# A change to a kernel

A Trainium2 kernel in raw Bass. Each change is traced through the code before it is run; then its result is given, and at the end why.

## The inputs

From the reference program:

~~~python
kernel_name = 'mk_adaln_ffn_d2_seqx_r8_0a114b'
~~~

The reference program's inputs, by name, type and shape:

~~~text
x: float32 [32, 32, 256]
cond_2048: float32 [32, 256]
L0_cond_b: float32 [256]
L0_ffn_attn_norm_w: float32 [256]
L0_ffn_q_w: float32 [2048, 256]
L0_ffn_k_w: float32 [512, 256]
L0_ffn_v_w: float32 [512, 256]
L0_ffn_o_w: float32 [256, 2048]
L0_ffn_q_norm_w: float32 [128]
L0_ffn_k_norm_w: float32 [128]
L0_ffn_ffn_norm_w: float32 [256]
L0_ffn_gate_w: float32 [8, 256]
L0_ffn_wg: float32 [8, 176, 256]
L0_ffn_wu: float32 [8, 176, 256]
L0_ffn_wd: float32 [8, 256, 176]
L1_cond_ada_w: float32 [256, 1536]
L1_cond_ada_b: float32 [1536]
L1_cond_qkv_w: float32 [256, 6144]
L1_cond_qkv_b: float32 [6144]
L1_cond_out_w: float32 [2048, 256]
L1_cond_out_b: float32 [256]
L1_cond_ffn_w1: float32 [256, 1024]
L1_cond_ffn_b1: float32 [1024]
L1_cond_ffn_w2: float32 [1024, 256]
L1_cond_ffn_b2: float32 [256]
L1_ffn_A: float32 [8, 64, 256]
L1_ffn_B: float32 [8, 256, 64]
L1_ffn_Wr: float32 [8, 256]
L1_ffn_br: float32 [8]
~~~

## The kernel

This version passes the check below. Parts that the changes do not touch are left out, as marked.

~~~python
from contextlib import ExitStack
import numpy as np
import concourse.bass as bass
from concourse import mybir
ALU = mybir.AluOpType
ACT = mybir.ActivationFunctionType
F32 = mybir.dt.float32
U32 = mybir.dt.uint32
F32R = mybir.dt.float32r
AX_X = mybir.AxisListType.X
P = 128
D = 256
DH = 128
DK = D // P
BATCH, SEQ = 32, 32
TOK = BATCH * SEQ
TILES = TOK // P
BT = P // SEQ
HQ, HKV = 16, 4
REP = HQ // HKV
BANK = 512
# ... lines 22 to 31 left out
MM = MLP // P
RANK = 64
ER = NE * RANK
MR = ER // P
# ... lines 36 to 41 left out
SS = 3
# ... lines 43 to 55 left out
def build_program(nc, x_tok, x_T, cond_T, cols, consts, rope_w, w_qkv0, w_o0, w_gate0, w_moe, w_ada,
                  w_attn1, w_ffn1, w_lora, w_r, out):
    with ExitStack() as ctx:
        def sb(name, shape, dt=F32):
            return ctx.enter_context(nc.sbuf_tensor(name, shape, dt))
        def sem(name):
            return ctx.enter_context(nc.semaphore(name))
# ... lines 63 to 73 left out
        hid = sb("hid", [P, TILES, D])
# ... lines 75 to 82 left out
        bd = sb("bd", [P, 2, 16, BT, SEQ])
# ... lines 84 to 100 left out
        ps = ctx.enter_context(nc.psum_tensor("ps", [P, 8, BANK], F32))
# ... lines 102 to 113 left out
        attnT4 = attnT.rearrange("p (h b q) -> p h b q", h=HQ, b=BT)
        ropew = sm_e[:].rearrange("p h k -> p (h k)").rearrange("p (i d) -> p i d", i=4)
        wada = bd[:].rearrange("p r a b c -> p (r a b c)")[:, 0:DK * 6 * D].rearrange("p (m n) -> p m n", m=DK)
        def carve(sizes):
            at, found = 0, []
            for n in sizes:
                found.append(work[:, at:at + n])
                at += n
            assert at <= 9728, at
            return found
        NQK = QKV0 - BANK
        NR = 5
        PAIR = 2
        shifts = work[:, 0:P * DK * SEQ // 4]
        toep = work[:, P * DK * SEQ // 4:3 * P * DK * SEQ // 4].rearrange("p (i m s l) -> p i m s l", i=SEQ, m=DK, s=PAIR)
# ... lines 129 to 133 left out
        block_mask = scratch[:, 3 * SEQ:5 * SEQ].rearrange("p (s l) -> p s l", s=PAIR)
        raw_, qr, kn, r2, qkT, v0_ = carve([NR * BANK, NQK, BANK, BANK, NQK, 2 * BANK])
        raw = raw_.rearrange("p (r n) -> p r n", r=NR)
# ... lines 137 to 151 left out
        z2 = kT1.rearrange("p (t n) -> p t n", t=TILES)
        g32 = v1_[:, 0:2 * BANK].rearrange("p (r n) -> p r n", r=2)
        hmk = v1_[:, 3 * BANK:6 * BANK].rearrange("p (r n) -> p r n", r=3)
        cb1 = work[:, 0:4 * TOK].rearrange("p (r n) -> p r n", r=MR)
        h1 = bd[:].rearrange("p r a b c -> p (r a b c)").rearrange("p (r n) -> p r n", n=BANK)
        selT = work[:, 4 * TOK + 6 * BANK:5 * TOK + 6 * BANK]
        w_hi2 = w_hi[:].rearrange("p s k n -> p (s k) n")
        w_lo2 = w_lo[:].rearrange("p s k n -> p (s k) n")
        hid_hi, hid_lo = w_hi2[:, 8:10, :], w_lo2[:, 8:10, :]
        down_hi, down_lo = (w[:, 10:12, :].rearrange("p a b -> p (a b)")[:, 0:SS * D].rearrange("p (r n) -> p r n", r=SS)
                            for w in (w_hi2, w_lo2))
        def flat(ap):
            return ap.rearrange("p a b -> p (a b)")
        def f32(ap):
            return ap.bitcast(F32)
        def batches(ap, n):
            return ap.rearrange("p (b l) -> p b l", b=n)
        def over(ap, n):
            return ap.unsqueeze(len(ap.shape)).broadcast_to([*ap.shape, n])
        def rep4(ap, n):
            return ap.unsqueeze(1).broadcast_to([ap.shape[0], n, *ap.shape[1:]])
# ... lines 173 to 179 stand in the diff
        ld_late = [sem(f"ld_late{i}") for i in range(NPROJ - RAWS)]
        ld_ada = sem("ld_ada")
        ld_small = sem("ld_small")
        ld_xtok = sem("ld_xtok")
        ld_o0 = sem("ld_o0")
        ld_slice = [sem(f"ld_slice{i}") for i in range(SS)]
        st_comb = sem("st_comb")
        ld_cb = [sem(f"ld_cb{i}") for i in range(SS)]
        ld_cb_second = [sem(f"ld_cb_second{i}") for i in range(SS)]
        ld_cb1 = [sem(f"ld_cb1_{i}") for i in range(CHUNKS * MR)]
        ld_tail = sem("ld_tail")
        stored = sem("stored")
        s_out1 = sem("out1")
        s_proj1 = sem("proj1")
        s_piece_lo = sem("piece_lo")
        s_o0_head = sem("o0_head")
        s_combT_ready = sem("combT_ready")
        s_hm_ready = sem("hm_ready")
        s_hm_used = sem("hm_used")
        s_slice_lo = sem("slice_lo")
        s_hmk_used = sem("hmk_used")
# ... lines 201 to 214 left out
        s_ada_mm = sem("ada_mm")
        s_bd_zero = sem("bd_zero")
# ... lines 217 to 223 left out
        s_y_act = sem("y_act")
        s_y_dve = sem("y_dve")
# ... lines 226 to 228 left out
        s_proj0 = sem("proj0")
        s_pv0 = sem("pv0")
        s_v0_ready = sem("v0_ready")
        s_raw_ready = sem("raw_ready")
# ... lines 233 to 278 left out
        s_h2_ready = sem("h2_ready")
        s_hn_ready = sem("hn_ready")
        s_glog = sem("glog")
        s_comb = sem("comb")
        s_x1_ready = sem("x1_ready")
        s_z_ready = sem("z_ready")
        s_xn1_ready = sem("xn1_ready")
        s_pv1_lo = sem("pv1_lo")
        s_acc1 = sem("acc1")
        s_x2_ready = sem("x2_ready")
        s_z2_ready = sem("z2_ready")
        s_z2T = sem("z2T")
        s_xn3_ready = sem("xn3_ready")
        s_bd1 = sem("bd1")
        s_ghi = sem("ghi")
        s_x4_ready = sem("x4_ready")
        s_x4_split = sem("x4_split")
        s_rlog = sem("rlog")
        s_wsel = sem("wsel")
        s_hmk_ready = sem("hmk_ready")
        block = ctx.enter_context(nc.Block())
# ... lines 300 to 305 stand in the diff
        PIECES = (0, 0, 4, 4, 8, 12, 12, 16)
        LAST_UNIT = (1, 3, 4, 6)
        NP1 = 4 * GROUPS + 4
        C0_DONE = 6
        NM = CHUNKS * MI
        NF = CHUNKS * MM
        NL = CHUNKS * MR
        HD = DH // 2
        MOE = ([(m, c) for c in range(CHUNKS) for m in range(SS)]
               + [(m, c) for m in range(SS, MI - 2) for c in range(CHUNKS)]
               + [(m, c) for c in range(CHUNKS) for m in range(MI - 2, MI)])
        UNIT = {mc: n for n, mc in enumerate(MOE)}
        EARLY = TILES - 1
        PIECE_TURNS = (9, 11, 13, 15)
        def up_turn(f):
            return UNIT[f - SS, CHUNKS - 1] + 1
        def down_turn(f):
            return UNIT[f - SS, CHUNKS - 1] + 3
        Z_BEHIND = (4, 6, 8, 10)
        FFN = [(m, c) for c in range(CHUNKS) for m in range(MM)]
        SLICE_SLOT = (2, 4, 5, 0)
        HIDDEN = (6, 7, 2, 3)
        Z2_BANK = (6, 7, 3, 6, 6, 7, 6, 7)
        X2_BEHIND = (7, 8, 9, 10)
        Z2_BEHIND = (11,)
        def up_bank(n):
            return 3 - n % 2 if n < MM else 4 + n % 4
        def x2s_at(t):
            return hid[:, t, :] if t < CT else x2s[:, t, :]
        def z2_at(t):
            return hid[:, CT + t, :] if t < CT else z2[:, t, :]
        LORA = [(m, c) for c in range(CHUNKS) for m in (0, 3, 1, 2)]
        def parts_of(n, f):
            if MI <= n < MI + MM:
                slot = SLICE_SLOT[f // 2]
                return tuple(w[:, slot, f % 2, :].rearrange("p (a b) -> p a b", b=P) for w in (w_hi, w_lo))
            return strm_hi[:, f % SS], strm_lo[:, f % SS]
# ... lines 343 to 351 stand in the diff
        def piece_free(i):
            j, s = divmod(i - WSLOTS, 4)
            u = LAST_UNIT[j]
            return (s_out1, 4 * (u + 1)) if s == 3 else (s_proj1, 12 * u + 4 * (s + 1))
        @block.sync
        def _(sp):
# ... lines 358 to 363 stand in the diff
            sp.dma_start(ropew, rope_w).then_inc(ld_small, 16)
            sp.dma_start(gate_w[:], w_gate0).then_inc(ld_small, 16)
            sp.dma_start(r_w[:], w_r).then_inc(ld_small, 16)
            sp.dma_start(cond[:], cond_T).then_inc(ld_ada, 16)
            sp.dma_start(wada, w_ada).then_inc(ld_ada, 16)
            sp.wait_ge(s_piece_lo, NPROJ)
            sp.dma_start(wo0, w_o0).then_inc(ld_o0, 16)
            sp.dma_start(xres[:], x_tok).then_inc(ld_xtok, 16)
            for f in range(SS):
                sp.dma_start(raw_t[:, f, :], w_moe[f]).then_inc(ld_slice[f], 16)
            def spread(dst, layer, m, width, done_sem, s=slice(0, TOK)):
                lo, at = m * P, 0
                parts = []
                while at < P:
                    e = (lo + at) // width
                    n = min(P - at, (e + 1) * width - lo - at)
                    parts.append((e, at, n))
                    at += n
                if len(parts) == 1:
                    e, at, n = parts[0]
                    parts = [(e, 0, n // 2), (e, n // 2, n - n // 2)]
                for e, at, n in parts:
                    sp.dma_start(dst[at:at + n, :], comb_dram[layer, e:e + 1, s].broadcast_to([n, s.stop - s.start])).then_inc(done_sem, 16)
# ... lines 387 to 437 left out
        def _(pool):
            G = nc.gpsimd
# ... lines 440 to 444 left out
            def inv_root(dst, src, n, scale, eps, done_sem):
                link(G.tensor_scalar(dst, src, scale, eps, ALU.mult, ALU.add))
                G.tensor_tensor(dst, dst, half[:, 0:n], ALU.pow).then_inc(done_sem, 1)
            def piece_lo(i, raw, slot):
                pool.wait_ge(s_piece_hi, i + 1)
                G.tensor_tensor(flat(w_lo[:, slot]), raw, flat(f32(w_hi[:, slot])),
                                ALU.subtract).then_inc(s_piece_lo, 1)
            def slice_lo(n, f, parts, last=True):
                pool.wait_ge(s_slice_hi, n + 1)
                hi, lo = parts_of(n, f)
                ins = G.tensor_tensor(flat(lo[:, 0:parts, :]), raw_t[:, f % SS, 0:parts * P],
# ... lines 456 to 458 left out
            link(G.memset(half[:], -0.5))
            pool.wait_ge(s_toep, BT)
            for i in range(NPROJ):
                piece_lo(i, raw0(i), i)
            def stats0(t):
                pool.wait_ge(s_squares, (4 * QK + 1) * t + 1)
                inv_root(stat[:, 8 + t:9 + t], stat[:, t:t + 1], 1, 1.0 / D, 1e-6, s_yrstd)
                r = stat[:, 8 + t:9 + t]
                pool.wait_ge(s_yrstd, t + 1)
                for a, n in ((0, HKV), (HKV, HQ)):
                    pool.wait_ge(s_squares, (4 * QK + 1) * t + 1 + HKV if a == 0 else (4 * QK + 1) * (t + 1))
                    if t >= 2:
                        pool.wait_ge(s_s0_taken, t - 1)
                        pool.wait_ge(s_roped, QK * (t - 1))
                    dst = nrt[:, t % 2, a:a + n]
                    link(G.tensor_scalar(dst, ssq[:, t % 2, a:a + n], r, r, ALU.mult, ALU.mult))
                    link(G.tensor_scalar(dst, dst, 1.0 / DH, 1e-6, ALU.mult, ALU.add))
                    link(G.tensor_tensor(dst, dst, half[:, 0:n], ALU.pow))
                    G.tensor_scalar(nrm[:, t % 2, a:a + n], dst, r, 1.0 if a == 0 else DH ** -0.5,
                                    ALU.mult, ALU.mult).then_inc(s_nrm_ready, 1)
            def rstd_h(t):
                pool.wait_ge(s_hsq, t + 1)
                inv_root(stat[:, 24 + t:25 + t], stat[:, 16 + t:17 + t], 1, 1.0 / D, 1e-6, s_frstd)
            for t in range(TILES):
# ... lines 483 to 491 stand in the diff
                G.tensor_tensor(act_lo[:, :, s], h2[:, :, s], f32(act_hi[:, :, s]),
                                ALU.subtract).then_inc(s_h2_ready, 1)
            def up_lo(f):
                slice_lo(f, f, 4)
            def down_part_lo(f):
                pool.wait_ge(s_down_hi, f + 1)
                G.tensor_tensor(down_lo[:, f % SS, :], raw_t[:, f % SS, 2 * D:3 * D], f32(down_hi[:, f % SS, :]),
                                ALU.subtract).then_inc(s_down_lo, 1)
            rstd_h(EARLY - 1)
            h2_lo(0)
            h2_lo(1)
            up_lo(0)
            down_part_lo(0)
            for t in range(2, EARLY):
                h2_lo(t)
            for f in range(1, SS):
                up_lo(f)
# ... lines 509 to 514 stand in the diff
                        up_lo(f)
                    if n == down_turn(f):
                        down_part_lo(f)
                if n in PIECE_TURNS:
                    i = PIECE_TURNS.index(n)
                    piece_lo(NPROJ + i, raw_p[:, i % RAWS, :], i)
            def mod_lo(n, t, src, done_sem):
                pool.wait_ge(s_mod_hi, n + 1)
                G.tensor_tensor(act_lo[:, :, t * P:(t + 1) * P], src.rearrange("p (m n) -> p m n", m=DK),
                                f32(act_hi[:, :, t * P:(t + 1) * P]), ALU.subtract).then_inc(done_sem, 1)
            for c in range(CHUNKS):
                for t in range(c * CT, (c + 1) * CT + 2):
                    if t < (c + 1) * CT:
                        pool.wait_ge(s_lnst, t + 1)
                        inv_root(stat[:, 32 + t:33 + t], bst[:, t, 7:8], 1, 1.0, 1e-6, s_lrstd)
                    if t >= c * CT + 2:
                        mod_lo(t - 2, t - 2, mt[:, t % 2, :], s_xn1_ready)
            for i in range(RAWS, NP1 - 1):
                piece_lo(NPROJ + i, raw_p[:, i % RAWS, :], i % WSLOTS)
            for c in range(CHUNKS):
                for t in range(c * CT, (c + 1) * CT):
# ... lines 536 to 547 left out
            G.tensor_tensor(flat(strm_lo[:, MM % SS, 2:4, :]), raw_t[:, 0, 2 * D:3 * D],
                            flat(f32(strm_hi[:, MM % SS, 2:4, :])), ALU.subtract).then_inc(s_slice_lo, 1)
            for m in (1, 2):
                slice_lo(MI + MM + m + 1, MM + m, 2)
        @block.scalar
        def _(act):
            A = nc.scalar.activation
            squares = [0]
            def square(src, n, total):
                if squares[0] >= 3:
                    act.wait_ge(s_squares, squares[0] - 2)
                A(junk[:, squares[0] % 3, 0:n], src, ACT.Square, accum_out=total).then_inc(s_squares, 1)
                squares[0] += 1
            def piece_hi(i, raw_slot, slot):
                act.wait_ge(ld_piece[raw_slot], 16 * ((i - NPROJ) // RAWS + 2))
                A(flat(w_hi[:, slot]), raw_p[:, raw_slot, :], ACT.Copy).then_inc(s_piece_hi, 1)
            def slice_hi(n, f, parts, last=True):
                uses = f // SS + 1 if n < MI else (MI - 1 - f % SS) // SS + 1 + f // SS + 1
                act.wait_ge(ld_slice[f % SS], 16 * uses)
                ins = A(flat(parts_of(n, f)[0][:, 0:parts, :]), raw_t[:, f % SS, 0:parts * P], ACT.Copy)
                if last:
                    ins.then_inc(s_slice_hi, 1)
# ... lines 570 to 589 stand in the diff
                    A(act_hi[:, m, t * P:(t + 1) * P], ps[:, Y_BANK, m * P:(m + 1) * P], ACT.Copy,
                      scale=c_("anw", m)).then_inc(s_yhi, 1)
            def square_y(t):
                square(hid[:, t, :], D, stat[:, t:t + 1])
            def exp0(t):
                act.wait_ge(s_s0_shifted, t + 1)
                A(sm_e[:], sm_s[:], ACT.Exp).then_inc(s_e0, 1)
            def take_proj(t, k):
                n = NPROJ * t + k
                act.wait_ge(s_proj0, n + 1)
                src = ps[:, k % 4, :]
                if k == NPROJ - 1:
                    act.wait_ge(s_yrstd, t + 1)
                    if t >= 2:
                        act.wait_ge(s_pv0, 4 * (t - 1))
                    A(v0[:, t % 2, :], src, ACT.Copy, scale=stat[:, 8 + t:9 + t]).then_inc(s_v0_ready, 1)
                    return
                if t >= 2:
# ... lines 608 to 614 stand in the diff
                for h in range(4):
                    square(src[:, h * DH:(h + 1) * DH], DH, ssq[:, t % 2, at + h:at + h + 1])
            def take_qkT(t):
                if t >= 1:
                    act.wait_ge(s_s0, t)
                for k in range(QK):
# ... lines 621 to 627 stand in the diff
            def square_h(t):
                act.wait_ge(s_hid_attn, t + 1)
                A(hn[:, t, :], hid[:, t, :], ACT.Square, accum_out=stat[:, 16 + t:17 + t]).then_inc(s_hsq, 1)
            def norm_h(t):
                act.wait_ge(s_frstd, t + 1)
                A(hn[:, t, :], hid[:, t, :], ACT.Copy, scale=stat[:, 24 + t:25 + t]).then_inc(s_hn_ready, 1)
            def h2_hi(t):
                s = slice(t * P, (t + 1) * P)
                act.wait_ge(s_h2_f32, t + 1)
                A(act_hi[:, :, s], h2[:, :, s], ACT.Copy).then_inc(s_h2_hi, 1)
            def route_exp(g, count):
                act.wait_ge(s_gsh, count)
                A(rt[:, 2, g], rt[:, 1, g], ACT.Exp).then_inc(s_gexp, 1)
            def take_pv0(t):
                if t >= 1:
                    act.wait_ge(s_o0_head, HQ * t)
                for b in range(BT):
                    act.wait_ge(s_pv0, BT * t + b + 1)
                    A(attnT4[:, :, b, :], ps[:, 4 + b, :].rearrange("p (h q) -> p h q", h=HQ),
                      ACT.Copy).then_inc(s_pv0_copied, 1)
            for i in range(3):
                piece0_hi(i)
            act.wait_ge(ld_cols, 16)
            act.wait_ge(s_conv_mm, 1)
            take_conv(Y_FIRST)
            take_y(0)
# ... lines 654 to 660 stand in the diff
                if s == TILES:
                    square_h(EARLY - 1)
                    norm_h(EARLY - 2)
                    exp0(s - 1)
                    norm_h(EARLY - 1)
                    h2_hi(0)
                    h2_hi(1)
                    act.wait_ge(s_proj0, NPROJ * TILES)
                    slice_hi(0, 0, 4)
                    down_part_hi(0)
                if s < TILES:
                    for k in range(1, 3):
                        take_proj(s, k)
                if 1 <= s < TILES:
                    take_pv0(s - 1)
                if s < TILES:
                    for k in range(3, NPROJ):
                        take_proj(s, k)
                    take_qkT(s)
                if 2 <= s < TILES:
                    square_h(s - 2)
# ... lines 682 to 691 left out
            def hidden_hi(n):
# ... lines 693 to 695 left out
                A(hid_hi[:, n % 2, :], hm[:, n % 3, :], ACT.Copy).then_inc(s_hm_hi, 1)
            def gate(n):
# ... lines 698 to 700 left out
                A(sg[:, n % 2, :], ps[:, 4 + 2 * (n % 2), :], ACT.Silu).then_inc(s_sg_ready, 1)
            def take_combT(c):
                act.wait_ge(s_combT_psum, CT * (c + 1))
                A(cmbT[0:NE, c * BANK:(c + 1) * BANK], ps[0:NE, 2 + c, :], ACT.Copy).then_inc(s_combT_ready, 1)
# ... lines 705 to 729 left out
            def take_x1(t):
                act.wait_ge(s_zT, t + 1)
                src = ps[:, 6 + t % 2, 0:D].rearrange("p (m n) -> p m n", m=DK)
                A(xT[:, :, t * P:(t + 1) * P], src, ACT.Copy).then_inc(s_xT1_copied, 1)
            def mod_hi(n, t, src):
                act.wait_ge(s_mod, n + 1)
                A(act_hi[:, :, t * P:(t + 1) * P], src.rearrange("p (m n) -> p m n", m=DK),
                  ACT.Copy).then_inc(s_mod_hi, 1)
            def take_x2(t):
                act.wait_ge(s_x2T, t + 1)
                A(x2s_at(t), ps[:, (2 if t < CT else 4) + t % 2, 0:D], ACT.Copy).then_inc(s_x2s_copied, 1)
            def mod2_hi(t):
                mod_hi(TILES + t, t, mt2[:, t % 4, :])
            def take_proj1(u):
                j = UNITS[u][0]
                for k in range(12):
# ... lines 746 to 759 left out
                    if k < 8:
                        if k == 0 and u >= 1:
                            act.wait_ge(s_s1, u)
                        dst, b = (qT1, "bq") if k < 4 else (kT1, "bk")
                        h = k % 4
                        A(dst[:, h * BANK:(h + 1) * BANK], src, ACT.Identity,
                          bias=c_(b, 4 * j + h)).then_inc(s_q1_copied, 1)
                    else:
                        if k == 8 and u >= 2:
                            act.wait_ge(s_pv1, 4 * (u - 1))
                        A(v1[:, u % 2, k - 8, :], src, ACT.Copy).then_inc(s_q1_copied, 1)
                if u == 0:
                    mod_hi(TILES - 1, TILES - 1, mt[:, 1, :])
            def take_pv1(u, heads):
                for h in heads:
# ... lines 775 to 778 left out
                    A(flat(strm_hi[:, n % SS]), ps[:, 4 + n % 2, :], ACT.Identity,
# ... lines 780 to 788 left out
            def last_piece():
                i = NP1 - 1
                used_sem, count = piece_free(i)
                act.wait_ge(used_sem, count)
                piece_hi(NPROJ + i, i % RAWS, i % WSLOTS)
            TAKEN = ((), (6, 7, 8), (9,), (10, 11, 12), (13, 14, 15), (16, 17), (18,), ())
            for u in range(U):
# ... lines 796 to 807 left out
                A(sm_e[:], sm_s[:], ACT.Exp, scale=DH ** -0.5).then_inc(s_e1, 1)
                if u >= 1:
                    take_pv1(u - 1, (2, 3))
                for i in TAKEN[u]:
                    used_sem, count = piece_free(i)
                    act.wait_ge(used_sem, count)
                    piece_hi(NPROJ + i, i % RAWS, i % WSLOTS)
            def gelu(n):
# ... lines 816 to 819 left out
                A(g32[:, n % 2, :], ps[:, up_bank(n), :], ACT.Gelu, bias=c_("b1", m)).then_inc(s_gelu, 1)
            def hidden1_hi(n):
# ... lines 822 to 828 left out
                A(w_hi2[:, HIDDEN[n % 4], :], g32[:, n % 2, :], ACT.Copy).then_inc(s_ghi, 1)
# ... lines 830 to 832 left out
            A(junk[:, 0, 0:1], half[:, 0:1], ACT.Gelu)
# ... lines 834 to 857 left out
            A(flat(strm_hi[:, MM % SS, 2:4, :]), raw_t[:, 0, 2 * D:3 * D], ACT.Copy).then_inc(s_slice_hi, 1)
            def x4_hi(c):
                s = slice(c * BANK, (c + 1) * BANK)
                for m in range(DK):
                    act.wait_ge(s_x4_ready, DK * c + m + 1)
                    A(act_hi[:, m, s], xT[:, m, s], ACT.Copy).then_inc(s_x4_hi, 1)
            def router_exp(c):
                act.wait_ge(s_rsh, c + 1)
                A(rt[:, 2, c * CT:(c + 1) * CT], rt[:, 1, c * CT:(c + 1) * CT], ACT.Exp).then_inc(s_rexp, 1)
            def take_ups(first, end):
                for n in range(first, end):
                    act.wait_ge(s_lora_up, n + 1)
                    A(h1[:, n, :], ps[:, 4 + n % 4, :], ACT.Copy).then_inc(s_up_copied, 1)
            def take_selT(c):
                act.wait_ge(s_selT_psum, CT * (c + 1))
                A(selT[0:NE, c * BANK:(c + 1) * BANK], ps[0:NE, c, :], ACT.Copy).then_inc(s_selT_ready, 1)
# ... lines 874 to 883 left out
            take_ups(2, MR)
            take_selT(0)
            router_exp(1)
            take_ups(MR, NL)
            take_selT(1)
        @block.vector
        def _(dve):
            done = [0]
            V = nc.vector
            def link(ins):
                done[0] += 1
                ins.then_inc(s_dve_chain, 1)
                dve.wait_ge(s_dve_chain, done[0])
            dve.wait_ge(ld_consts, 16)
            link(V.transpose(edge[:, 0, :], k_("causal")))
            V.tensor_scalar(edge[:, 1, :], edge[:, 0, :], 0.0, None, ALU.is_ge)
            link(V.tensor_reduce(side, ident.rearrange("p (g r) -> p g r", g=4), AX_X, ALU.add))
            link(V.tensor_tensor(odd, side[:, 0:PAIR], side[:, PAIR:2 * PAIR], ALU.add))
            link(V.tensor_tensor(block_mask, rep(edge[:, 1, :], PAIR), over(odd, SEQ), ALU.mult))
            dve.wait_ge(ld_x, 16)
            for m in range(DK):
# ... lines 905 to 923 stand in the diff
                for m in range(DK):
                    V.scalar_tensor_tensor(act_lo[:, m, s], ps[:, Y_BANK, m * P:(m + 1) * P], c_("anw", m),
                                           f32(act_hi[:, m, s]), ALU.mult, ALU.subtract).then_inc(s_ylo, 1)
# ... lines 927 to 933 stand in the diff
                                ALU.mult).then_inc(s_tables_ready, 1)
            dve.wait_ge(s_tables_ready, 4)
            V.tensor_copy(ident_r[:], ident).then_inc(s_mask_ready, 1)
            V.tensor_copy(causal_r[:], k_("causal")).then_inc(s_mask_ready, 1)
            def rope(t):
                for k in range(QK):
                    m = QK * t + k
                    at = (k + 1) % QK
                    dve.wait_ge(s_raw_ready, QK * t + at + 1)
                    src = raw[:, at, :]
                    i = 0
                    if k == 0 and t >= 1:
                        dve.wait_ge(s_qkT_in_psum, QK * t)
                    if k == QK - 1:
                        dve.wait_ge(s_nrm_ready, 2 * t + 1)
                        link(V.tensor_tensor(kn.rearrange("p (h d) -> p h d", h=4), src.rearrange("p (h d) -> p h d", h=4),
                                             over(nrm[:, t % 2, 0:HKV], DH), ALU.mult))
                        src = kn
                        i = 2
                    s4 = src.rearrange("p (h d) -> p h d", h=4)
                    q4 = qr[:, k * BANK:(k + 1) * BANK].rearrange("p (h d) -> p h d", h=4)
# ... lines 955 to 966 left out
            def softmax0_tail(t):
                softmax_ratio(s_e0, t + 1)
                if t >= 1:
                    dve.wait_ge(s_pv0, BT * t)
                V.transpose(flat(pT[:]), flat(sm_e[:])).then_inc(s_bd0, 1)
            def softmax1_tail(u):
# ... lines 973 to 975 left out
                for b in range(BT):
                    rows = slice(SEQ * b, SEQ * (b + 1))
                    V.transpose(bd[rows, u % 2, :, b, :], sm_e[rows]).then_inc(s_bd1, 1)
# ... lines 979 to 991 left out
            def add_h(t):
                dve.wait_ge(s_o0_head, HQ * (t + 1))
                dve.wait_ge(s_squares, (4 * QK + 1) * t + 1)
                V.tensor_tensor(hid[:, t, :], ps[:, 7, 0:D], hid[:, t, :], ALU.add).then_inc(s_hid_attn, 1)
            for s in range(TILES):
# ... lines 997 to 1000 left out
                if s == 0:
                    dve.wait_ge(s_ada_mm, 1)
# ... lines 1003 to 1036 left out
            def one_hot(dst, k, g=slice(0, TILES)):
                return V.tensor_tensor(dst, rep(k_("iota"), g.stop - g.start), over(rt[:, 5, g, k], NE), ALU.is_equal)
            def route0(g, count):
# ... lines 1040 to 1042 left out
                dve.wait_ge(s_gexp, count)
# ... lines 1044 to 1084 left out
            def residual1(a):
# ... lines 1086 to 1088 left out
                link(V.tensor_tensor(hid[:, t2, :], ps[:, a, :].rearrange("p (b n) -> p b n", b=2), hid[:, t2, :], ALU.add))
                V.tensor_tensor(xres[:, t2, :], xres[:, t2, :], hid[:, t2, :], ALU.add).then_inc(s_x1_ready, 1)
# ... lines 1091 to 1093 left out
            def ln_apply(dst, src, t, r, done_sem):
                V.tensor_scalar(dst, src, bst[:, t, 6:7], stat[:, r + t:r + t + 1], ALU.subtract,
                                ALU.mult).then_inc(done_sem, 1)
            def modulate(src, n, t, dst, ring, scale, shift, done_sem):
                four = "p (m b l) -> p m b l"
                b4 = slice(BT * t, BT * (t + 1))
                m4 = dst.rearrange(four, m=DK, b=BT)
                if t >= ring:
                    dve.wait_ge(done_sem, t - ring + 1)
                link(V.tensor_tensor(m4, src.rearrange(four, m=DK, b=BT),
                                     over(ada[:, scale * DK:(scale + 1) * DK, b4], SEQ), ALU.mult))
                V.tensor_tensor(m4, m4, over(ada[:, shift * DK:(shift + 1) * DK, b4], SEQ), ALU.add).then_inc(s_mod, 1)
            def ln1(tiles):
                a = tiles[0]
# ... lines 1108 to 1134 left out
            def add_out(u):
                j, c = UNITS[u]
                dve.wait_ge(s_out1, 4 * (u + 1))
                for m in range(DK):
                    dst, src = yT[:, m, c * BANK:(c + 1) * BANK], ps[:, 6 + m, :]
                    if j == 0:
                        ins = V.tensor_copy(dst, src)
                    else:
                        ins = V.tensor_tensor(dst, src, dst, ALU.add)
# ... lines 1144 to 1167 left out
            for u in range(U):
# ... lines 1169 to 1178 left out
                if u == 0:
                    dve.wait_ge(s_bd_zero, 1)
# ... lines 1181 to 1269 left out
        def _(pe):
# ... lines 1271 to 1273 left out
            def split_mm(dst, terms, start=True, stop=True, **flags):
                for i, (ah, al, bh, bl) in enumerate(terms):
                    mm(dst, ah, bh, start=start and i == 0, stop=False, **flags)
                    mm(dst, ah, bl, start=False, stop=False, **flags)
                    last = mm(dst, al, bh, start=False, stop=stop and i == len(terms) - 1, **flags)
                return last
            pe.wait_ge(ld_consts, 16)
            pe.wait_ge(ld_cols, 16)
            flags = dict(skip_group_check=True)
            for m in range(DK):
                for g in range(PAIR):
                    for r in range(2):
                        at = r * BANK // 2
                        for q in range(2 * PAIR):
                            c, s = divmod(q, PAIR)
                            pick = ident.rearrange("p (g s i c) -> p g s c i", g=PAIR, s=PAIR, c=2)[:, g, s, c]
                            dst = ps[SEQ * q:SEQ * (q + 1), 4 + PAIR * m + g, at:at + BANK // 2]
                            mm(dst.rearrange("p (i b) -> p i b", b=BATCH), c_("convb", m).broadcast_to([P, SEQ]),
                               over(pick[:, r * 8:(r + 1) * 8], BATCH), start=(r == 0), stop=False, **flags)
            pe.wait_ge(s_xturn, DK * CHUNKS)
            for i in range(SEQ):
                if i % (SEQ // 4) == 0:
                    pe.wait_ge(s_toep, 4 * i // SEQ + 1)
                c = i % 2
                for m in range(DK):
                    for g in range(PAIR):
                        rows = slice(2 * SEQ * g, 2 * SEQ * (g + 1))
                        at = i // 2 * BATCH
                        last = mm(ps[2 * SEQ * c:2 * SEQ * (c + 1), 4 + PAIR * m + g, at:at + BATCH],
                                  toep[rows, i, m].rearrange("p s l -> p (s l)"), xpos[rows, m, :, i],
# ... lines 1304 to 1311 stand in the diff
            def turn_y(t):
                conv_taken(1 if t < Y_FIRST.stop else 2)
                if t >= 1:
                    pe.wait_ge(s_qkT_copied, QK * (t - 1) + 2)
                for m in range(DK):
                    last = nc.tensor.transpose(ps[:, Y_BANK, m * P:(m + 1) * P], hid[:, t, m * P:(m + 1) * P], ident)
                last.then_inc(s_ytok_T, 1)
            def proj(t, ks):
                for k in ks:
                    if t == 0:
                        pe.wait_ge(s_piece_lo, k + 1)
                    if k == 0:
                        pe.wait_ge(s_ylo, DK * (t + 1))
                    if k >= 4:
                        pe.wait_ge(s_squares, (4 * QK + 1) * t + 1 + 4 * (k - 3))
                    split_mm(ps[:, k % 4, :],
                             [(act_hi[:, m, tokens(t)], act_lo[:, m, tokens(t)], w_hi[:, k, m, :], w_lo[:, k, m, :])
                              for m in range(DK)]).then_inc(s_proj0, 1)
            def turn_qk(t, ks):
                for k in ks:
                    f = QK * t + k
                    pe.wait_ge(s_roped, f + 1)
                    if k < 3:
                        pe.wait_ge(s_squares, (4 * QK + 1) * t + 1 + 4 * (k + 3))
                    elif k == 3:
                        pe.wait_ge(s_v0_ready, t + 1)
                    else:
                        pe.wait_ge(s_qkT_copied, QK * t + 1)
                    for h in range(4):
                        last = nc.tensor.transpose(ps[:, QK_BANK[k], h * DH:(h + 1) * DH],
                                                   qr[:, k * BANK + h * DH:k * BANK + (h + 1) * DH], ident)
                    last.then_inc(s_qkT_in_psum, 1)
            def scores0(t):
# ... lines 1345 to 1347 left out
                if t >= 1:
                    pe.wait_ge(s_s0_taken, t)
                    pe.wait_ge(s_pv0_copied, BT * t)
                mm(ps[:, 4, :].rearrange("p (h k) -> p h k", h=HQ), ident_r[:], rep(causal_r[:], HQ),
                   start=True, stop=False, **flags)
                pe.wait_ge(s_qkT_copied, QK * (t + 1))
                for h in range(HQ):
                    for b in range(BT):
# ... lines 1356 to 1360 left out
            def pv0(t):
# ... lines 1362 to 1365 left out
                for j in range(HKV):
                    for b in range(BT):
                        rows = slice(SEQ * b, SEQ * (b + 1))
                        last = mm(ps[:, 4 + b, j * P:(j + 1) * P], v0[rows, t % 2, j * DH:(j + 1) * DH],
                                  pT[rows, REP * j:REP * (j + 1), :].rearrange("p h q -> p (h q)"),
# ... lines 1371 to 1374 left out
            def oproj(t):
                pe.wait_ge(s_pv0_copied, BT * (t + 1))
                for h in range(HQ):
                    mm(ps[:, 7, 0:D], attnT[:, h * P:(h + 1) * P], wo0[:, h, :], start=(h == 0),
                       stop=(h == HQ - 1)).then_inc(s_o0_head, 1)
                    if t + 1 < TILES and h % REP == REP - 1:
                        turn_qk(t + 1, TURNS[h // REP])
                        if h // REP == 2 and t + 2 < TILES:
                            turn_y(t + 2)
                    if t + 1 < TILES and h == HQ - 3:
                        turn_qk(t + 1, (QK - 1,))
            def turn_h(t):
                pe.wait_ge(s_hn_ready, t + 1)
                if t >= 3:
                    pe.wait_ge(s_h2_f32, t - 2)
                for m in range(DK):
                    last = nc.tensor.transpose(ps[:, t % 3, m * P:(m + 1) * P], hn[:, t, m * P:(m + 1) * P], ident)
                last.then_inc(s_hnT, 1)
            def logits0(t):
                pe.wait_ge(s_h2_f32, t + 1)
                for m in range(DK):
# ... lines 1396 to 1402 stand in the diff
                if s == 0:
                    pe.wait_ge(ld_ada, 32)
                    conv_taken(2)
                    for n in range(NADA):
                        for m in range(DK):
                            last = mm(ps[:, 4, n * BATCH:(n + 1) * BATCH], wada[:, m, n * P:(n + 1) * P], cond[:, m, :],
                                      start=(m == 0), stop=(m == DK - 1))
                    last.then_inc(s_ada_mm, 1)
                if s == TILES:
                    pe.wait_ge(ld_small, 48)
                    for t in range(3):
                        turn_h(t)
                    keep_warm(16, 5)
                    for t in range(3, 5):
                        turn_h(t)
                    for t in range(2):
                        logits0(t)
                    keep_warm(8, 5)
                if s >= 1:
                    if s == 1:
                        pe.wait_ge(ld_o0, 16)
                    pv0(s - 1)
                    if s == TILES:
                        logits0(2)
                        for t in range(5, EARLY):
                            turn_h(t)
                        for t in range(3, EARLY):
                            logits0(t)
                    if s < TILES:
                        proj(s, (NPROJ - 2, NPROJ - 1))
# ... lines 1433 to 1441 stand in the diff
                return [(hi[:, part + k, :], lo[:, part + k, :], act_hi[:, k, s], act_lo[:, k, s]) for k in range(DK)]
            def moe_up(n):
                m, c = MOE[n]
                s = slice(c * BANK, (c + 1) * BANK)
                if c == 0:
                    pe.wait_ge(s_slice_lo, m + 1)
                if m == 0:
                    pe.wait_ge(s_h2_ready, CT * (c + 1))
                if n >= 2:
                    pe.wait_ge(s_sg_ready, n - 1)
                split_mm(ps[:, 4 + 2 * (n % 2), :], halves(parts_of(m, m), 0, s)).then_inc(s_moe_g, 1)
                if n == 1:
                    turn_h(EARLY)
                    pe.wait_ge(s_hid_attn, TILES)
                if n >= 2:
                    pe.wait_ge(s_hu_ready, n - 1)
                split_mm(ps[:, 5 + 2 * (n % 2), :], halves(parts_of(m, m), DK, s)).then_inc(s_moe_u, 1)
            def turn_comb(c):
                pe.wait_ge(s_comb, c + 1)
                for t in range(CT):
                    nc.tensor.transpose(ps[0:NE, 2 + c, t * P:(t + 1) * P], rt[:, 9, c * CT + t, :],
# ... lines 1463 to 1522 left out
            def scores1(u):
# ... lines 1524 to 1528 left out
                for h in range(4):
                    for t in range(CT):
                        for b in range(BT):
# ... lines 1532 to 1536 left out
            def pv1(u, h):
                n = 4 * u + h
                if h == 0:
                    pe.wait_ge(s_q1_copied, 12 * (u + 1))
                    pe.wait_ge(s_bd1, BT * (u + 1))
                if n >= 2:
                    pe.wait_ge(s_pv1_lo, n - 1)
                for t in range(CT):
                    last = mm(ps[:, 4 + n % 2, t * P:(t + 1) * P], v1[:, u % 2, t, h * DH:(h + 1) * DH],
                              bd[:, u % 2, 4 * h + t].rearrange("p b q -> p (b q)"), start=True, stop=True)
                last.then_inc(s_pv1, 1)
            def out1(u, h):
# ... lines 1549 to 1558 left out
                for m in range(DK):
                    at = (h % 2) * D + m * P
                    last = split_mm(ps[:, 6 + m, :], [(w_hi[:, w, h // 2, at:at + P], w_lo[:, w, h // 2, at:at + P],
# ... lines 1562 to 1626 left out
            for t in range(CT):
                keep_warm((14, 14, 6, 14)[t], 0)
                turn_z(t)
            keep_warm(16, 0)
# ... lines 1631 to 1685 left out
            keep_warm(8, 5)
# ... lines 1687 to 1712 left out
            def lora_down(n):
                m, c = LORA[n]
                pe.wait_ge(s_hmk_ready, n + 1)
                rows = raw_t[:, 1, 2 * D:3 * D] if m == MR - 1 else raw_t[:, (MM + m) % SS, D:2 * D]
                for t in range(CT):
                    bank = (2 * c + t // 2 + 2) % 4
                    last = mm(ps[:, bank, (t % 2) * D:(t % 2 + 1) * D], hmk[:, n % 3, t * P:(t + 1) * P], rows,
# ... lines 1720 to 1737 left out
def _constants():
# ... lines 1739 to 1742 left out
    return np.concatenate([
        np.eye(P), np.tile(np.concatenate([cos, cos], 1), (BT, 1)), np.tile(np.concatenate([-sin, sin], 1), (BT, 1)),
        np.tile(causal, (BT, 1)), np.tile(np.arange(NE), (P, 1))], axis=1).astype(np.float32)
def kernel(**inputs):
# ... lines 1747 to 1764 left out
    arrays = {
        "x_tok": _by_row(x, TILES),
        "x_T": _by_row(x.T, DK),
        "cond_T": _by_row(a["cond_2048"].T, DK),
# ... lines 1769 to 1793 left out
~~~

## The check

Each version is built for the chip and then run in the instruction-level simulator with its race detector on. The run must end, and the outputs must be finite and agree with the reference within bounds. A version can fail by a data race, a semaphore race, a deadlock, NaN or inf, wrong values, a read of memory that it has not written, or a refusal by the build. The simulator fills memory that was never written with NaN and refuses most reads of bytes that still belong to an earlier tile.

## Change 1, to the kernel above

~~~diff
--- before.py
+++ after.py
@@ -173,7 +173,8 @@
         def rep(ap, n):
             return ap.unsqueeze(1).broadcast_to([ap.shape[0], n, ap.shape[1]])
         ld_x = sem("ld_x")
-        ld_shifts = sem("ld_shifts")
+        QUARTERS = 4
+        ld_shifts = [sem(f"ld_shifts{r}") for r in range(QUARTERS)]
         ld_cols = sem("ld_cols")
         ld_consts = sem("ld_consts")
         ld_piece = [sem(f"ld_piece{i}") for i in range(RAWS)]
@@ -300,6 +301,7 @@
         QK = NPROJ - 1
         ORDER = (QK - 1, *range(QK - 1), QK)
         QK_BANK = (2, 3, 0, 1, 2)
+        MOVED = 2
         Y_FIRST, Y_REST = slice(0, 2), slice(2, TILES)
         U = GROUPS * CHUNKS
         UNITS = ((0, 0), (0, 1), (1, 0), (1, 1), (2, 0), (3, 0), (3, 1), (2, 1))
@@ -343,9 +345,9 @@
         def conv_out(q, b, tiles):
             c, s = divmod(q, PAIR)
             rows = slice(SEQ * b, SEQ * (b + 1))
-            src = ps[SEQ * q:SEQ * (q + 1), 4:8, :].rearrange("p e (i t b) -> p e i t b", i=SEQ // 2, b=BT)
-            dst = hid[rows].rearrange("p t (e s i c) -> p s c e i t", e=4, s=PAIR, c=2)
-            return dst[:, s, c, :, :, tiles], src[:, :, :, tiles, b]
+            src = ps[SEQ * q:SEQ * (q + 1), 4:8, :].rearrange("p e (i t b) -> p e t i b", i=SEQ // 2, b=BT)
+            dst = hid[rows].rearrange("p t (e s i c) -> p s c e t i", e=4, s=PAIR, c=2)
+            return dst[:, s, c, :, tiles], src[:, :, tiles, :, b]
         def raw0(i):
             return raw_p[:, i, :] if i < RAWS else raw_x[:, i - RAWS, :]
         Y_BANK = 3
@@ -358,6 +360,7 @@
             sp.dma_start(col[:], cols).then_inc(ld_cols, 16)
             sp.dma_start(cst[:], consts).then_inc(ld_consts, 16)
             sp.dma_start(xT[:], x_T).then_inc(ld_x, 16)
+            sp.wait_ge(ld_shifts[QUARTERS - 1], 48)
             for i in range(NPROJ):
                 sp.dma_start(raw0(i), w_qkv0[ORDER[i]]).then_inc(ld_piece[i] if i < RAWS else ld_late[i - RAWS], 16)
             sp.wait_ge(s_conv_mm, 1)
@@ -483,9 +486,6 @@
                 stats0(t)
                 if t >= 2:
                     rstd_h(t - 2)
-                if t == 0:
-                    pool.wait_ge(s_ada_mm, 1)
-                    G.memset(bd[:], 0.0).then_inc(s_bd_zero, 1)
             def h2_lo(t):
                 s = slice(t * P, (t + 1) * P)
                 pool.wait_ge(s_h2_hi, t + 1)
@@ -509,6 +509,8 @@
                 down_part_lo(f)
             rstd_h(EARLY)
             h2_lo(EARLY)
+            pool.wait_ge(s_ada_mm, 1)
+            G.memset(bd[:], 0.0).then_inc(s_bd_zero, 1)
             for n in range(NM):
                 for f in range(SS, MI):
                     if n == up_turn(f):
@@ -570,20 +572,24 @@
             def down_part_hi(f):
                 A(down_hi[:, f % SS, :], raw_t[:, f % SS, 2 * D:3 * D], ACT.Copy).then_inc(s_down_hi, 1)
             run = P * DK * SEQ // 4
-            flat_w = lambda g, n: bass.AP(tensor=cond_T.tensor, offset=cond_T.offset + g * run, ap=[[1, SEQ], [1, n]])
-            for g in range(BT - 1):
-                act.dma_start(shifts[SEQ * g:SEQ * (g + 1), :], flat_w(g, run)).then_inc(ld_shifts, 16)
-            act.dma_start(shifts[SEQ * (BT - 1):P, 0:run - SEQ], flat_w(BT - 1, run - SEQ)).then_inc(ld_shifts, 16)
+            flat_w = lambda at, groups, n: bass.AP(tensor=cond_T.tensor, offset=cond_T.offset + at,
+                                                   ap=[[run, groups], [1, SEQ], [1, n]])
+            act.wait_ge(ld_consts, 16)
+            for r in range(QUARTERS):
+                at, end = r * run // QUARTERS, (r + 1) * run // QUARTERS
+                end = end - SEQ if r == QUARTERS - 1 else end
+                act.dma_start(shifts[:, at:end], flat_w(at, BT, end - at)).then_inc(ld_shifts[r], 16)
+            act.dma_start(shifts[0:SEQ * (BT - 1), run - SEQ:run],
+                          flat_w(run - SEQ, BT - 1, SEQ)).then_inc(ld_shifts[QUARTERS - 1], 16)
             edge_w = bass.AP(tensor=cols.tensor, offset=cols.offset + (P - 1) * NCOLS + COLS["convw"][0] + SEQ,
                              ap=[[1, SEQ], [1, SEQ]])
-            act.dma_start(shifts[SEQ * (BT - 1):P, run - SEQ:run], edge_w).then_inc(ld_shifts, 16)
+            act.dma_start(shifts[SEQ * (BT - 1):P, run - SEQ:run], edge_w).then_inc(ld_shifts[QUARTERS - 1], 16)
             def piece0_hi(i):
                 act.wait_ge(ld_piece[i] if i < RAWS else ld_late[i - RAWS], 16)
                 A(flat(w_hi[:, i]), raw0(i), ACT.Copy).then_inc(s_piece_hi, 1)
-            def take_conv(tiles):
-                for q in range(PAIR):
-                    for b in range(BT):
-                        A(*conv_out(q, b, tiles), ACT.Copy).then_inc(s_y_act, 1)
+            def take_conv(tiles, count=PAIR * BT):
+                for n in range(count):
+                    A(*conv_out(n // BT, n % BT, tiles), ACT.Copy).then_inc(s_y_act, 1)
             def take_y(t):
                 act.wait_ge(s_ytok_T, t + 1)
                 for m in range(DK):
@@ -608,7 +614,11 @@
                     act.wait_ge(s_nrm_ready, 2 * (t - 1))
                 if t >= 1:
                     act.wait_ge(s_roped, QK * (t - 1) + k if k else QK * t)
-                A(raw[:, k, :], src, ACT.Copy).then_inc(s_raw_ready, 1)
+                if t >= 1 or k != 1:
+                    A(raw[:, k, :], src, ACT.Copy).then_inc(s_raw_ready, 1)
+                if k == 0 and t == 0:
+                    act.wait_ge(s_proj0, 2)
+                    A(raw[:, 1, :], ps[:, 1, :], ACT.Copy).then_inc(s_raw_ready, 1)
                 if k == 0 and t >= 1:
                     exp0(t - 1)
                 at = 4 * k
@@ -621,7 +631,7 @@
                     f = QK * t + k
                     act.wait_ge(s_qkT_in_psum, f + 1)
                     A(qkT[:, k * BANK:(k + 1) * BANK], ps[:, QK_BANK[k], :], ACT.Copy).then_inc(s_qkT_copied, 1)
-                    if k == 3 and t + 1 < TILES:
+                    if k == (3 if t >= 1 else 4) and t + 1 < TILES:
                         take_y(t + 1)
                 if t + 1 < TILES:
                     square_y(t + 1)
@@ -654,7 +664,7 @@
             square_y(0)
             for i in range(3, NPROJ):
                 piece0_hi(i)
-            take_conv(Y_REST)
+            take_conv(Y_REST, PAIR * BT - MOVED)
             for s in range(TILES + 1):
                 if s < TILES:
                     take_proj(s, 0)
@@ -905,19 +915,18 @@
                 for c in range(CHUNKS):
                     s = slice(c * BANK, (c + 1) * BANK)
                     V.transpose(yT[:, m, s], xT[:, m, s]).then_inc(s_xturn, 1)
-            dve.wait_ge(ld_shifts, 16 * (BT + 1))
             every = "p i m l -> p (i m) l"
-            for r in range(4):
+            for r in range(QUARTERS):
+                dve.wait_ge(ld_shifts[r], 48 if r == QUARTERS - 1 else 16)
                 i = slice(r * SEQ // 4, (r + 1) * SEQ // 4)
                 n = DK * SEQ // 4
                 src = shifts.rearrange("p (i m l) -> p i m l", i=SEQ, m=DK)[:, i].rearrange(every)[:, :, ::-1]
                 dst = toep[:, i].rearrange("p i m s l -> p (i m) s l")
                 V.tensor_tensor(dst, src.unsqueeze(2).broadcast_to([P, n, PAIR, SEQ]), rep4(block_mask, n),
                                 ALU.mult).then_inc(s_toep, 1)
-            def take_conv(tiles):
-                for q in range(PAIR, 2 * PAIR):
-                    for b in range(BT):
-                        V.tensor_copy(*conv_out(q, b, tiles)).then_inc(s_y_dve, 1)
+            def take_conv(tiles, first=PAIR * BT):
+                for n in range(first, 2 * PAIR * BT):
+                    V.tensor_copy(*conv_out(n // BT, n % BT, tiles)).then_inc(s_y_dve, 1)
             def y_lo(t):
                 dve.wait_ge(s_yhi, DK * (t + 1))
                 s = slice(t * P, (t + 1) * P)
@@ -927,7 +936,7 @@
             dve.wait_ge(s_conv_mm, 1)
             take_conv(Y_FIRST)
             y_lo(0)
-            take_conv(Y_REST)
+            take_conv(Y_REST, PAIR * BT - MOVED)
             dve.wait_ge(ld_small, 48)
             for i in range(4):
                 V.tensor_tensor(tables[:, i, :], k_("cos" if i % 2 == 0 else "sin"), ropew[:, i, :],
@@ -1304,8 +1313,9 @@
                                   start=False, stop=True, **flags)
             last.then_inc(s_conv_mm, 1)
             def conv_taken(rounds):
-                pe.wait_ge(s_y_act, PAIR * BT * rounds)
-                pe.wait_ge(s_y_dve, PAIR * BT * rounds)
+                moved = MOVED if rounds == 2 else 0
+                pe.wait_ge(s_y_act, PAIR * BT * rounds - moved)
+                pe.wait_ge(s_y_dve, PAIR * BT * rounds + moved)
             def keep_warm(n, bank, at=0):
                 for _ in range(n):
                     nc.tensor.transpose(ps[:, bank, at:at + P], ident, ident)
@@ -1396,7 +1406,9 @@
                     last = mm(ps[:, 3, t * NE:(t + 1) * NE], h2[:, m, tokens(t)], gate_w[:, m, :],
                               start=(m == 0), stop=(m == DK - 1))
                 last.then_inc(s_glog, 1)
+            keep_warm(12, 0)
             turn_y(0)
+            keep_warm(6, 0)
             for s in range(TILES + 1):
                 if s < TILES:
                     proj(s, range(NPROJ - 2 if s >= 1 else NPROJ))
@@ -1433,9 +1445,8 @@
                     oproj(s - 1)
                 if s < TILES:
                     if s == 0:
-                        turn_qk(0, range(QK - 1))
+                        turn_qk(0, range(QK))
                         turn_y(1)
-                        turn_qk(0, (QK - 1,))
                     scores0(s)
             def halves(slice_parts, part, s):
                 hi, lo = slice_parts
~~~

### Trace

1. Hunks in order.
 - `ld_shifts` becomes four semaphores.
 - `MOVED = 2` is added.
 - `conv_out` swaps its `i` and `t` axes (`ps` banks 4 to 7 into `hid`).
 - The SP queue waits for `ld_shifts[3] >= 48` before the weight pieces.
 - Pool's `bd` memset moves behind `h2_lo(EARLY)`.
 - The shift loads become four column quarters, a tail and an edge, after a wait on `ld_consts`.
 - ACT `take_conv` gets a count.
 - `take_proj(0, 0)` also copies `raw[:, 1, :]`.
 - `take_y(1)` moves after k = 4.
 - Round 2 of the conv copies is split 6 to ACT and 10 to DVE, and DVE waits per quarter of `shifts`.
 - `conv_taken` changes its counts.
 - PE gains `keep_warm(12, 0)` and `keep_warm(6, 0)`, and `turn_qk(0, range(QK))` now comes before `turn_y(1)`.

2. Shift loads. `run` = 128·2·32/4 = 2048.
 - Quarter 0 writes columns 0:512, quarter 1 writes 512:1024, quarter 2 writes 1024:1536 and quarter 3 writes 1536:2016, each on 128 partitions.
 - The source of partition 32g+s, column c is g·2048 + s + c, the same element as before.
 - The highest read is 3·2048 + 31 + 2015 = 8190, the same maximum as the old group 3.
 - The tail fills columns 2016:2048 on partitions 0:96, and `edge_w` fills them on partitions 96:128. Every byte is written once.

3. Legality of these DMAs. The destination is `[128, n]` and the source pattern is `[4, 32, n]`. Element counts agree: 4·32·512 = 65536 = 128·512. The SBUF side steps partitions in dim 0 only, and the multi-step side is DRAM, where overlapping source reads are harmless. Whether the builder asks for equal ranks is shown by no printed line. This stays a small open risk of refusal.

4. Counts on the shift semaphores. Quarters 0 to 2 have one DMA each, so 16. The last has quarter, tail and edge, so 48. DVE waits `48 if r == QUARTERS - 1 else 16`, and SP waits for 48. Every wait is for the full sum, so a partial count cannot meet it.

5. Does DVE quarter r read only landed columns? `shifts` is viewed as `(i m l)`, with 64 columns per i. Quarter r takes i = 8r to 8r+7, which is columns 512r to 512r+511. The `::-1` reverses l inside each group of 32. Quarter 3 needs columns up to 2047, covered by the 48. Closed.

6. Start-up cycle? SP issues cols, consts and x before its new wait. ACT waits for `ld_consts`, already issued by SP, then issues the shifts. SP resumes once they land, and issues the pieces. `piece0_hi` waits for pieces behind ACT's own DMA issues. No cycle.

7. `conv_out` shapes.
 - Source column is i·32 + t·4 + b. `src[:, :, tiles, :, b]` has shape [32, 4, nt, 16].
 - Destination channel is (e s i c), 4·2·16·2 = 256. `dst[:, s, c, :, tiles]` has shape [32, 4, nt, 16].
 - Both orders are (e, t, i), so the mapping is unchanged, with three free dims as before.

8. Conv split counts.
 - Round 1: ACT n = 0..7, DVE n = 8..15, giving 8 and 8.
 - Round 2: ACT n = 0..5, DVE n = 6..15, giving totals 14 and 18.
 - `conv_taken(2)` waits for 16−2 = 14 and 16+2 = 18. `conv_taken(1)` waits for 8 and 8.
 - n = 6, 7 are q = 1, b = 2, 3, so all sixteen blocks are copied once. `hid` destinations are disjoint.

9. Do the two engines now share a bank × quadrant? Before, ACT read partitions 0:64 and DVE 64:128. Now DVE's n = 6, 7 read partitions 32:64 of banks 4 to 7, and ACT's n = 4, 5 read the same partitions.
 - Round 1 of ACT is ordered ahead: DVE's `y_lo(0)` waits for `s_yhi` 2, incremented by `take_y(0)`, which waits on `s_ytok_T` and so on `conv_taken(1)`.
 - Within round 2 nothing orders ACT n = 4, 5 against DVE n = 6, 7.
 - Both accesses are reads of finished data. The Trainium skill's PSUM page says simultaneous reads by two engines of one bank × quadrant do collide on the chip.
 - In program order DVE takes n = 6, 7 right after the two short `y_lo(0)` operations, about 384 elements each. ACT first runs `square_y(0)`, the remaining `piece0_hi(i)` from 3 on, and four blocks of q = 0. The likely schedule separates them in time, but no semaphore does.
 - So no value is at risk from a write, while a detector that counts unordered PSUM reads would report it. This one remains open.

10. `take_proj` for t = 0.
 - k = 0: wait for `s_proj0` 1, copy raw 0, wait for 2, copy raw 1, four squares.
 - k = 1: no copy, four squares of bank 1. `s_raw_ready` still rises in the order raw 0, raw 1, and rope's first wait is for at+1 = 2.
 - PE needs no square before its k = 1 product, since only `k >= 4` waits. Bank 1 is rewritten at k = 5, after `s_squares` 1+8, which is behind both reads.

11. The `take_y(1)` move.
 - PE now runs turn_qk(0, 0..4), then turn_y(1). k = 4 reuses bank 2 and waits for `s_qkT_copied` 1, given by ACT's first copy.
 - turn_y(1) writes bank 3 and waits for 2, the copy of k = 1 out of bank 3.
 - ACT copies k = 0..4, then waits for `s_ytok_T` 2. Both orders match.
 - For t ≥ 1, ACT keeps k == 3, and `oproj` still issues turn_y inside its third turn group, as before.
 - Could DVE wait for y_hi(1) ahead of `s_roped` 5? The DVE loop head and the end of `rope` are left out, so this is not settled by a printed line.

12. The `bd` memset. `wada` aliases `bd` and is last read by the ada matmuls, ordered by `s_ada_mm`. The printed consumer waits on `s_bd_zero` 1 at u == 0, before `softmax1_tail` writes the diagonal blocks. Pool reaches the memset before the MoE loop, depending on nothing from attention 1. No cycle. `h1` uses `bd` only in the last stage.

13. `keep_warm` on bank 0. It follows the conv products (banks 4 to 7), and its first 12 transposes read `ident` after `ld_consts`. Bank 0 has no reader until `proj(0, 0)`, which starts its group with `start=True` on the same engine. Matmuls keep program order per the Trainium skill's TensorE page. Closed.

14. Weighing. Loads, counts, shapes, the raw copy order and the moved memset all close. Two doubts remain: the 3-D source against a 2-D destination, and, the riskiest, the shared quadrant 1 of banks 4 to 7. The latter is two reads of settled data, for which `conv_taken(2)` with 14 and 18 protects the next write. It is a real hardware hazard if the reads coincide, but the instruction order on the two engines makes coincidence unlikely, and no byte is written. The forecast leans narrowly to a pass, with a PSUM conflict as the main alternative.

Verdict before the run: it passes the check (chance of passing: 57 in 100).

### Result

The version failed with a data race.

~~~text
PsumBankConflict: PSUM bank conflict (core 0): DVE READ(ps) and the earlier Activation READ(ps) both use PSUM bank 4, partitions 32-63, and nothing orders them: the earlier instruction is Activation instruction #29 and engine DVE is only synchronized with Activation instructions through #19.
Prior Instruction I-733 : ACT Activation out=[dt.float32@hid_set+66080:[[2048, 32], [64, 4], [256, 6], [2, 16]]] in=[dt.float32@ps_set+133129:[[4096, 32], [512, 4], [4, 6], [32, 16]], 0, 1, 0] func=ActivationFunctionType.Copy  update:S[y_act]++1
Current Instruction I-2295 : DVE TensorCopy out=[dt.float32@hid_set+131616:[[2048, 32], [64, 4], [256, 6], [2, 16]]] in=[dt.float32@ps_set+133130:[[4096, 32], [512, 4], [4, 6], [32, 16]]]  update:S[y_dve]++1
~~~

## Trying a fix

Step 9 found it: offset 133129 is ACT's round-2 block n = 5 and offset 133130 is DVE's n = 6, both in quadrant 1, bank 4. DVE must take the moved blocks only after `s_y_act` reaches 14.

~~~diff
--- before.py
+++ after.py
@@ -926,5 +926,7 @@
                                 ALU.mult).then_inc(s_toep, 1)
             def take_conv(tiles, first=PAIR * BT):
-                for n in range(first, 2 * PAIR * BT):
+                for n in (*range(PAIR * BT, 2 * PAIR * BT), *range(first, PAIR * BT)):
+                    if n == first and n < PAIR * BT:
+                        dve.wait_ge(s_y_act, 2 * PAIR * BT - MOVED)
                     V.tensor_copy(*conv_out(n // BT, n % BT, tiles)).then_inc(s_y_dve, 1)
             def y_lo(t):
~~~

DVE copies n = 8 to 15, waits for all 14 ACT copies, then takes 6 and 7; the later PE writes still wait for 14 and 18. ACT's second round needs loaded pieces and `take_y(0)`, not DVE's second round, so no cycle appears. No `s_y_act` increment follows the fourteenth. The remaining risk is a fault hidden behind this one, likely around the later `take_y(1)` or the moved `bd` memset. Chance of passing: 87 in 100.

The patched version passed the check.

The run confirms the added order: the version passed the simulator's check, though the patched version was not run on a chip. The patch cures the fault. The wait for 14 is exact, since blocks 4 and 5 are ACT's last two of round 2. `MOVED = 2` and the split of 6 and 10 stay; what is given up is the overlap of DVE's two moved copies with ACT's second round. The added wait is not the only possible mend: with `MOVED = 4`, ACT's second round would read only partitions 0-31 and DVE's partitions 32-127. That was not run.

## Why change 1 failed

The rule comes from the message: two engines on one bank and quadrant need an order, reads included. Before the change ACT's blocks lay in partitions 0-63 and DVE's in 64-127, so in these copies the two never shared a quadrant of banks 4 to 7. The page named in step 9 says ACT and DVE reads that coincide in one bank and quadrant raise `PSUM_COLLISION` and mostly return wrong data. On a chip the results would be at risk whenever the two reads coincide; this was not run.

The trace in hindsight. Step 9 found the exact pair and stated that "nothing orders ACT n = 4, 5 against DVE n = 6, 7". It then leaned on "The likely schedule separates them in time, but no semaphore does", and step 14 turned that into a pass. The unchecked assumption was that likely timing could stand in for an order under a race detector. In the failing version's printed lines `s_y_act` and `s_y_dve` are waited on only by PE. DVE's last wait before the moved copies is for `s_yhi` 2, which ACT raises before its second round, and ACT's own waits there do not depend on DVE's second round.

Step 14's remark that `conv_taken(2)` protects the next write is true but does nothing for two reads.

Step 9 also gives the `y_lo(0)` operations "about 384 elements each". Each covers 128 tokens; 384 = 4·6·16 is the size of one round 2 conv copy. Step 3's doubt about a build refusal is settled, since the version was built and reached the simulator. Step 14 counts two doubts, but step 11 had left a third one open, the order of DVE's waits around `take_y(1)`. The patched version leaves that part as it was and passed, so it was not a fault.

To carry over. When PSUM evacuation work is moved from one engine to another, map each block to its bank and 32-partition quadrant and look for an order by semaphores, direct or through another engine, between engines that now share one, even if both only read. Likely timing does not replace that order.
